# State-space mixer, attention and expert-routed low-rank MLP on sixteen sequences

A Trainium2 kernel in raw Bass, and a series of changes to it. Each change is traced through the code, then its result is given.

The kernel runs three blocks one after another: a mixer that fills `h_dram`, an attention block over eight pairs of sequences, and an MLP block over 128-row tiles. In attention, `visit` calls `body` for pairs 0 to 7 and then once more to drain the pipeline; each call walks nine slots of eight turns, and a unit's scores, transposes and values start in successive slots. Tensor writes PSUM banks, Scalar and Vector copy results out as a high part and a low part, GpSimd scales the probabilities, and Sync issues loads and stores. The four `ht` tiles hold the next pair's rows while Vector works out `mv` and `rstd`; in the last visits they serve as staging for weights and residual rows. Counting semaphores order the engines, and every wait names the number of increments it needs.

## The inputs

The reference program's inputs, by name, type and shape:

~~~text
x: float32 [16, 128, 64, 2]
txt: float32 [16, 77, 1024]
L0_tok_log_dt: float32 [128]
L0_tok_B: float32 [128, 64, 2]
L0_tok_inv_A_real: float32 [128, 64]
L0_tok_A_imag: float32 [128, 64]
L0_attn_Wqkv: float32 [1024, 1088]
L0_attn_Wo: float32 [1024, 1024]
L0_ffn_base_W: float32 [1024, 1024]
L0_ffn_base_b: float32 [1024]
L0_ffn_router_W: float32 [15, 1024]
L0_ffn_router_b: float32 [15]
L0_ffn_A: float32 [8, 16, 1024]
L0_ffn_B: float32 [8, 1024, 16]
L0_ffn_expert_map: int32 [15]
~~~

## The kernel

This version passes the check below. Parts that the changes do not touch are left out, as marked.

~~~python
import math
from contextlib import ExitStack
import numpy as np
import concourse.bass as bass
from concourse import mybir
F32, F32R, I32 = mybir.dt.float32, mybir.dt.float32r, mybir.dt.int32
ALU, ACT, AX = mybir.AluOpType, mybir.ActivationFunctionType, mybir.AxisListType
SEQS, CH, STATES = 16, 128, 64
TXT, DM = 77, 1024
S = CH + TXT
TOK = SEQS * S
HEADS, HD = 32, 32
KC = DM // 128
EXPERTS, RANK, ROUTES = 8, 16, 15
ER = EXPERTS * RANK
EPS = 1e-5
AH = DM // 128
ROUND = 1.5 * 2.0 ** 23
TWO_PI = 6.28318
HCH = 16
MIX_STEPS = CH // HCH
QRING = 3
PAIRS = SEQS // 2
PT = 2 * S
SLOTS = 9
BANKS = 3
GH = 8
UNITS = 8
TILES = [(0, 0, CH), (0, CH, TXT), (1, 0, CH), (1, CH, TXT)]
FULL = TOK // 128
REST = TOK - FULL * 128
ARW = 144
EARLY = 3
TILES_OUT = FULL + 1
LATER = TILES_OUT - EARLY
RSQRT_GUESS = float(0x5F3759DF)
NEWTON = 3
def wait_count(eng, sem, count):
    if isinstance(count, int) and count <= 0:
        return
    eng.wait_ge(sem, count)
# ... lines 42 to 66 left out
RSQRT_LINKS = 1 + 3 * NEWTON
# ... lines 68 to 75 left out
def rsqrt_newton(nc, link, y, v, t):
    for k in range(RSQRT_LINKS):
        link(rsqrt_step(nc, k, y, v, t))
# ... lines 79 to 89 left out
def mixer_block(nc, ctx, io, W):
    def sb(name, shape, dt=F32):
        return ctx.enter_context(nc.sbuf_tensor(name, shape, dt))
    def sem(name):
        return ctx.enter_context(nc.semaphore(name))
# ... lines 95 to 100 left out
    Q = sb("Q", [128, QRING, HCH, 128])
    X, X2 = sb("X", [128, 2, HCH, AH, SEQS]), sb("X2", [128, 2, HCH, AH, SEQS])
    Y = sb("Y", [128, 2, HCH, 128])
    BANKS_STEP = HCH // 4
    ps = [ctx.enter_context(nc.psum_tensor(f"mix_ps{i}", [128, 4, 128], F32)) for i in range(2 * BANKS_STEP)]
# ... lines 106 to 116 left out
    LDT_IAR, BRE, BIM, AIM = par[:, 0:2], par[:, 2], par[:, 3], par[:, 4]
    DT, ARE, RE, TURNS, DRE, DIM_ = (small[:, i] for i in range(6))
# ... lines 119 to 122 left out
    PIECES = KC + 1
    h_rows = io["h_dram"].rearrange("(c s) (a b) -> a c s b", s=S, b=128)
    def piece(dst, k):
        return dst[:, k * DM:(k + 1) * DM]
    STORED_STEP = 16 * AH
    STEPS_LOADS, X_LOADS = 3, 4
    LAST, QUARTERS = MIX_STEPS - 1, 4
    FINE = LAST - 1
    Q_PARTS = FINE + 2 * QUARTERS
    SP_LAST = 2
    scratch = tab[:, 1].rearrange("p h a -> p (h a)")
    st = scratch[:, 0:24].rearrange("p (c a b) -> p c a b", c=2, a=2)
    mvt = scratch[:, 24:28].rearrange("p (c a) -> p c a", c=2)
    rs, rt, ve = (scratch[:, 28 + 2 * i:30 + 2 * i] for i in range(3))
    txt_done = sem("txt_done")
    with nc.Block() as block:
        @block.sync
        def _(sp):
# ... lines 141 to 150 left out
            for step in range(MIX_STEPS):
# ... lines 152 to 159 left out
                if step == FINE:
                    sp.wait_ge(q_ready, Q_PARTS)
                    for c in range(2):
                        sp.dma_start(W["ht"][0:TXT, 2 * c + 1, :], io["txt"][c]).then_inc(W["h_loaded"][2 * c + 1], 16)
                sp.wait_ge(y_copied, step + 1)
                for a in range(AH if step < LAST else SP_LAST):
# ... lines 166 to 168 left out
            for c in range(2):
                sp.dma_start(W["ht"][0:CH, 2 * c, :], io["h_dram"][c * S:c * S + CH, :]).then_inc(W["h_loaded"][2 * c], 16)
            sp.wait_ge(txt_copied, 16)
            sp.wait_ge(w2_copied, 32)
# ... lines 173 to 343 left out
        def _(pe):
            for step in range(MIX_STEPS):
                pe.wait_ge(x_ready, step + 1)
                pe.wait_ge(x2_ready, step + 1)
                if step < FINE:
                    pe.wait_ge(q_ready, step + 1)
                if step >= 2:
                    pe.wait_ge(y_copied, step - 1)
                for j in range(HCH):
                    out = ps[step % 2 * BANKS_STEP + j // 4][:, j % 4, :]
                    if step >= FINE and j % 4 == 0:
                        pe.wait_ge(q_ready, FINE + (step - FINE) * QUARTERS + j // 4 + 1)
                    for x, first in ((X, True), (X2, False)):
                        last = nc.tensor.matmul(out, x[:, step % 2, j].rearrange("p a c -> p (a c)"),
                                                Q[:, step % QRING, j, :], start=first, stop=not first)
                    if j % 4 == 3:
                        last.then_inc(mix_done, 1)
def attention_block(nc, ctx, io, W):
    def sb(name, shape, dt=F32):
        return ctx.enter_context(nc.sbuf_tensor(name, shape, dt))
    def pb(name, shape):
        return ctx.enter_context(nc.psum_tensor(name, shape, F32))
    def sem(name):
        return ctx.enter_context(nc.semaphore(name))
# ... lines 368 to 375 left out
    QR = 3 * HD + 4
# ... lines 377 to 382 left out
    P = sb("P", [128, 2, GH, CH + S])
    nmax, den, rden = (sb(n, [128, 2, 2, 2, 4]) for n in ("nmax", "den", "rden"))
    PTR = sb("PTR", [128, 2, GH, S + TXT])
# ... lines 386 to 409 left out
    SCALE = HD ** -0.5
    STACKS = 3
    MAIN = [("q", 0), ("q", 1), ("q", 2), "kv", ("q", 3), ("q", 4), ("q", 5), ("q", 6), ("q", 7)]
    Q_SLOT = [MAIN.index(("q", k)) for k in range(KC)]
    KV_SLOT = MAIN.index("kv")
    MAIN_BANK = [0, 1, 0, 1, 0, 1, 0, 1, 2]
    VT_BANK = 2
    V_SLOT = 6
    LN_SLOT = SLOTS - 1
    LN_AT, LN_BANK, FIRST_BANK = [0, 1, 3, 4, 6, 8, 10, 12], [0, 1, 0, 1, 1, 1, 1, 1], [i % BANKS for i in range(KC)]
    def ln_chunk(slot, i, after):
        at = (slot - LN_SLOT) % SLOTS * GH + i - after
        return LN_AT.index(at) if at in LN_AT else None
    def ln_pair(p, slot, first, last):
        if slot == LN_SLOT:
            return p + 1 if last is False else None
# ... lines 426 to 430 left out
    SCORE_SLOT = [5, 6, 7, 8, 9, 10, 11, 12]
    def att_unit(slot, lag):
        for back in range(2):
            if slot + back * SLOTS - lag in SCORE_SLOT:
                return back, SCORE_SLOT.index(slot + back * SLOTS - lag)
        return None
    WO_PIECES = len(MAIN)
    WO_RING = 4
    SPLIT_AT = [GH * (n + 1) + 4 + 3 * h for n in range(WO_PIECES - 1) for h in range(2)] + [GH * SLOTS + 1, GH * SLOTS + 3]
    LO_AFTER = 2
    def wo_piece(last, slot, i, after=0):
        turn = GH * slot + i - after + (GH * SLOTS if last is None else 0)
        return SPLIT_AT.index(turn) if last in (True, None) and turn in SPLIT_AT else None
    OUT_FROM, HALVES = 4, 2 * EARLY
    A_HI_AT, A_LO_AT = [0, 12, 28], [2, 14, 30]
    RES_SLOT = [1, 2, 3]
    aT = [[w[:, :, r * 128:(r + 1) * 128] for w in xT] for r in range(2)]
    def out_half(slot, i, after=0):
        at = GH * slot + i - OUT_FROM - after
        return (at // KC, at % KC) if 0 <= at < HALVES * KC else (None, None)
    def part_of(w, n):
# ... lines 452 to 459 left out
    def visit(body):
        def run():
            for p in range(PAIRS):
                body(p, p == 0, p == PAIRS - 1)
            body(PAIRS, False, None)
        return run
    def slots(p, first, last):
        for slot in range(SLOTS):
            def unit(lag, slot=slot):
                found = att_unit(slot, lag)
                if found is None:
                    return None
                back, j = found
                if (back and first) or (not back and last is None):
                    return None
                return (p - back, j)
            yield slot, (MAIN[slot] if last is not None else None), unit(0), unit(1), unit(2)
    with nc.Block() as block:
        @block.sync
        def _(sp):
            def load_h(p, s):
                c, t0, n = TILES[s]
                r0 = p * PT + (c * S + t0)
                sp.dma_start(ht[0:n, s, :], io["h_dram"][bass.ds(r0, n), :]).then_inc(h_loaded[s], 16)
            def stack_q(p, k):
                g, r = k // 2, k % 2
                wait_apart(sp, main_read, SLOTS * p + Q_SLOT[k] + 1, const_loaded, 32)
                wait_count(sp, scores_done, 64 * p + 16 * g - 16)
                for row, src in ((0, q_hi), (HD, q_hi), (2 * HD, q_lo)):
                    sp.dma_start(Qs[row:row + HD, g % 2, 4 * r:4 * r + 4, :].bitcast(F32),
                                 src[:, r, :].bitcast(F32)).then_inc(q_stacked[r], 16)
# ... lines 491 to 495 left out
            def load_wo(n):
# ... lines 497 to 503 left out
                sp.dma_start(wo_stage(n), src).then_inc(wo_loaded[n], 16)
            def load_at(t, par, done):
                sp.dma_start(W["at"][:, par], io["att_dram"].rearrange("(k p) t -> p k t", p=128)[:, :, t * 128:(t + 1) * 128]).then_inc(done, 16)
            def load_res(t):
                sp.dma_start(ht[:, RES_SLOT[t], :], io["h_dram"][t * 128:(t + 1) * 128, :]).then_inc(res_loaded[t], 16)
            def store_res(t):
                sp.wait_ge(half_read, 2 * t + 2)
                sp.dma_start(io["h_dram"][t * 128:(t + 1) * 128, :], ht[:, RES_SLOT[t], :]).then_inc(res_stored, 16)
            def body(p, first, last):
                for slot, main, sj, tj, aj in slots(p, first, last):
                    if slot == 1 and last is False:
                        sp.wait_ge(ln_turned, KC * p + KC)
                        for s in range(4):
                            load_h(p + 1, s)
                    if slot == 1 and last is True:
                        sp.wait_ge(ln_turned, KC * p + KC)
                        for k in range(4):
                            load_wo(k)
                    if last is True and 3 <= slot < 3 + WO_PIECES - WO_RING:
                        load_wo(slot + WO_RING - 3)
                    if last is True and slot == 6:
                        for q in att_stored:
                            sp.wait_ge(q, 16 * 2 * UNITS // 2)
                        for t in range(2):
                            load_at(t, t, ta_loaded[t])
                    if last is True and slot == 8:
                        sp.wait_ge(wo_lo, 12)
                        load_res(0)
                    if last is None and slot == 1:
                        sp.wait_ge(ta_lo, 2)
                        load_at(2, 0, ta_loaded[2])
                        sp.wait_ge(wo_lo, 16)
                        for t in (1, 2):
                            load_res(t)
                    if last is None and slot == 3:
                        store_res(0)
                        sp.wait_ge(ta_lo, 4)
                        load_at(EARLY + 1, 1, W["a_loaded"][1])
                    if last is None and slot == 5:
                        store_res(1)
                        sp.wait_ge(ta_lo, 6)
                        load_at(EARLY, 0, W["a_loaded"][0])
                    if main is not None and slot >= 1 and isinstance(MAIN[slot - 1], tuple):
                        stack_q(p, MAIN[slot - 1][1])
                    if slot == 0 and not first:
                        stack_q(p - 1, 7)
                    if aj is not None:
                        store_att(*aj)
# ... lines 552 to 561 left out
        def _(pe):
            def scores(p, j, i):
                g, b = j // 2, j % 2
                if i == 0:
                    for q in q_stacked:
                        pe.wait_ge(q, 16 * STACKS * (4 * p + g + 1))
                    if j == 0:
                        pe.wait_ge(main_read, SLOTS * p + KV_SLOT + 1)
                    if isinstance(p, int) and p + j == 0:
                        pe.wait_ge(rows_ready, 3)
                n = 64 * p + 8 * j + i
                wait_count(pe, scores_biased, n - 1)
                bank, q = sc[i % 2], Qs[0:QR, g % 2, i, b * S:(b + 1) * S]
                nc.tensor.matmul(bank[:, 0:CH], q[:, 0:CH], Ks[0:QR, g // 2, b, 0:CH], start=True, stop=True)
                nc.tensor.matmul(bank[0:TXT, CH:CH + S + 1], q[:, CH:S], Ks[0:QR, g // 2, b, :],
                                 start=True, stop=True).then_inc(scores_done, 1)
            def turn(p, j, i):
                if i % 4 == 0:
                    pe.wait_ge(probs_ready, 16 * p + 2 * j + i // 4 + 1)
# ... lines 581 to 600 left out
            def three(out, w, cols, i):
                for m, (a, x) in enumerate(((0, 0), (0, 1), (1, 0))):
                    last = nc.tensor.matmul(out, w[a][:, i, cols], xT[x][:, i, :], start=(i == 0 and m == 0),
                                            stop=(i == KC - 1 and m == 2))
                return last
            def turn_ln(p, i):
                banks = banks_of(p)
                if i == 0:
                    pe.wait_ge(xn_ready, 4 * p + 4)
                if banks[i] in banks[:i]:
                    pe.wait_ge(ln_read, KC * p + max(k for k in range(i) if banks[k] == banks[i]) + 1)
                else:
                    wait_count(pe, main_read, SLOTS * p - 2 + banks[i])
                for s, (c, t0, n) in enumerate(TILES):
                    at = c * S + t0
                    last = nc.tensor.transpose(pr[banks[i]][:, at:at + n], ht[0:n, s, i * 128:(i + 1) * 128], ident[0:n, 0:n])
                last.then_inc(ln_turned, 1)
            def turn_v(p):
                wait_apart(pe, main_read, SLOTS * p, const_ready)
                for c in range(2):
                    nc.tensor.transpose(pr[VT_BANK][:, 64 * c:64 * c + HD], vT[96:128, c * S:c * S + CH], ident[96:128, 96:128])
# ... lines 622 to 624 left out
            def main_step(p, slot, what, i):
                if i == 0:
# ... lines 627 to 634 left out
                    else:
                        pe.wait_ge(main_read, SLOTS * p + slot - 1)
                if slot == 0 and i > last_in(banks_of(p), 0):
                    pe.wait_ge(ln_read, KC * p + i + 1)
# ... lines 639 to 643 left out
                if i == KC - 1:
                    last.then_inc(main_done, 1)
            def out_step(half, k):
                t = half // 2
                if k == 0:
                    if half % 2 == 0:
                        pe.wait_ge(ta_lo, 2 * t + 2)
                    if half < 2:
                        pe.wait_ge(wo_lo, (10, 2 * WO_PIECES)[half])
                    if half < BANKS:
                        pe.wait_ge(main_read, SLOTS * PAIRS - 2 + half)
                    else:
                        pe.wait_ge(half_read, half - BANKS + 1)
# ... lines 657 to 660 left out
                if k == KC - 1:
                    last.then_inc(half_done, 1)
            def body(p, first, last):
                for slot, main, sj, tj, aj in slots(p, first, last):
                    for i in range(GH):
                        if sj is not None:
                            scores(*sj, i)
                        turning = tj if i >= 4 else aj
                        if turning is not None:
                            turn(*turning, (i + 4) % GH)
                        if main is not None:
                            main_step(p, slot, main, i)
                        if last is None and out_half(slot, i)[0] is not None:
                            out_step(*out_half(slot, i))
                        chunk, pair = ln_chunk(slot, i, 0), ln_pair(p, slot, first, last)
                        if chunk is not None and pair is not None:
                            turn_ln(pair, chunk)
                        if i == 6 and aj is not None:
                            values(*aj)
# ... lines 680 to 684 left out
        def _(act):
            def exp_head(p, j, i):
# ... lines 687 to 691 left out
                last.then_inc(exp_done, 1)
            def a_hi(t):
                act.wait_ge(ta_loaded[t], 16)
                if t >= 2:
                    act.wait_ge(half_done, 2 * (t - 1))
                nc.scalar.activation(aT[t % 2][0], W["at"][:, t % 2], ACT.Copy).then_inc(ta_hi, 1)
            def hi_ln(p, i):
                act.wait_ge(ln_turned, KC * p + i + 1)
                nc.scalar.activation(xT[0][:, i, :], pr[banks_of(p)[i]][:, 0:PT], ACT.Copy).then_inc(ln_hi, 1)
            def hi_part(p, slot):
                what, src = MAIN[slot], pr[MAIN_BANK[slot]]
                act.wait_ge(main_done, SLOTS * p + slot + 1)
                if what == "kv":
                    wait_count(act, scores_done, 64 * p)
                    if isinstance(p, int) and p == 0:
                        act.wait_ge(rows_ready, 2)
                    for v in range(2):
                        nc.scalar.activation(Ks[0:96, v, :, 0:S], src[0:96, 0:PT].rearrange("p (b t) -> p b t", b=2), ACT.Copy)
                    nc.scalar.activation(vT[96:128, :], src[96:128, 0:PT], ACT.Copy).then_inc(main_hi, 1)
                else:
                    k = what[1]
                    wait_count(act, q_stacked[k % 2], 16 * STACKS * (4 * p + k // 2))
                    nc.scalar.activation(q_hi[:, k % 2, :], src[:, 0:PT], ACT.Copy, scale=-SCALE).then_inc(main_hi, 1)
            def body(p, first, last):
                for slot, main, sj, tj, aj in slots(p, first, last):
                    for i in range(GH):
                        if i == 0 and slot == 0 and not first:
                            hi_part(p - 1, SLOTS - 1)
                        if i == 0 and slot >= 1 and main is not None:
                            hi_part(p, slot - 1)
                        chunk, pair = ln_chunk(slot, i, 1), ln_pair(p, slot, first, last)
                        if chunk is not None and pair is not None:
                            hi_ln(pair, chunk)
                        if sj is not None:
                            exp_head(*sj, i)
                        k = wo_piece(last, slot, i)
                        if k is not None:
                            act.wait_ge(wo_loaded[k // 2], 16)
                            nc.scalar.activation(half_of(part_of(W["wq_hi"], k // 2), k % 2), half_of(wo_stage(k // 2), k % 2),
                                                 ACT.Copy).then_inc(wo_hi, 1)
                        if last is None and GH * slot + i in A_HI_AT:
                            a_hi(A_HI_AT.index(GH * slot + i))
                        if i == 6 and aj is not None:
                            q, j = aj
                            act.wait_ge(av_done, 8 * q + j + 1)
                            wait_count(act, att_stored[j % 2], 16 * (4 * q + j // 2))
                            nc.scalar.activation(att[:, j % 2].rearrange("p c t -> p (c t)"), av[:, 0:2 * S], ACT.Copy).then_inc(att_copied, 1)
            act.wait_ge(const_ready, 1)
            for i in range(KC):
                hi_ln(0, i)
            visit(body)()
        @block.gpsimd
        def _(pool):
            def body(p, first, last):
                for slot, main, sj, tj, aj in slots(p, first, last):
                    for unit, half in ((tj, 1), (sj, 0)):
                        if unit is None:
                            continue
                        q, j = unit
                        pool.wait_ge(recip_done, 16 * q + 2 * j + half + 1)
                        for t, (n, cols) in enumerate(((CH, slice(0, CH)), (TXT, slice(CH, CH + S)))):
                            w = P[0:n, j % 2, 4 * half:4 * half + 4, cols]
                            r = rden[0:n, j % 2, half, t, :].unsqueeze(2).to_broadcast((n, 4, cols.stop - cols.start))
                            lastp = nc.gpsimd.tensor_tensor(w, w, r, ALU.mult)
                        lastp.then_inc(probs_ready, 1)
            nc.gpsimd.memset(Ks[:].bitcast(F32), 0.0).then_inc(rows_ready, 1)
            pool.wait_ge(rows_ready, 1)
            pool.wait_ge(const_loaded, 32)
            pool.wait_ge(xn_ready, 4)
            nc.gpsimd.tensor_copy(Ks[96:100], crow[96:100, 16:16 + 4 * (S + 1)].rearrange("p (v b t) -> p v b t", v=2, b=2)).then_inc(rows_ready, 1)
            nc.gpsimd.tensor_copy(Qs[96:100].rearrange("p s h t -> p (s h) t"),
                                  crow[96:100, 0:16].unsqueeze(2).to_broadcast((4, 16, PT))).then_inc(rows_ready, 1)
            visit(body)()
        RECIP_AT = (5, 2)
        LO_AT, KV_LO_AT = 1, 3
        STATS_AT, RSTD_RATE = 14, 1
        APPLY_AT, APPLY_EVERY = 38, 1
        CHAINS, TEXT_CHAINS = 8 + 4 + 1 + RSQRT_LINKS, 4 + 2
        @block.vector
        def _(dve):
            v = nc.vector
            def bias_head(p, j, i):
                wait_apart(dve, scores_done, 64 * p + 8 * j + i + 1, const_loaded, 32)
                for t, (n, cols, m) in enumerate(((CH, slice(0, CH), slice(CH, 2 * CH)), (TXT, slice(CH, CH + S), slice(0, S)))):
# ... lines 776 to 781 left out
            def copy_turned(p, j, i):
                dve.wait_ge(transposed, 64 * p + 8 * j + i + 1)
                if i == 0:
                    wait_count(dve, av_done, 8 * p + j - 1)
                v.tensor_copy(PTR[:, j % 2, i, :], pt[i % 2][:, 0:S + TXT]).then_inc(pT_copied, 1)
            def a_lo(t, half):
                dve.wait_ge(ta_hi, t + 1)
                v.tensor_tensor(half_of(aT[t % 2][1], half), half_of(W["at"][:, t % 2], half), half_of(aT[t % 2][0], half).bitcast(F32),
                                ALU.subtract).then_inc(ta_lo, 1)
            def add_half(half):
                t, cols = half // 2, slice(512 * (half % 2), 512 * (half % 2) + 512)
                dve.wait_ge(half_done, half + 1)
                dve.wait_ge(res_loaded[t], 16)
                v.tensor_tensor(ht[:, RES_SLOT[t], cols], pr[half % BANKS][:, 0:512], ht[:, RES_SLOT[t], cols], ALU.add).then_inc(half_read, 1)
            def lo_ln(p, i):
                dve.wait_ge(ln_hi, KC * p + i + 1)
                v.tensor_tensor(xT[1][:, i, :], pr[banks_of(p)[i]][:, 0:PT], xT[0][:, i, :].bitcast(F32), ALU.subtract).then_inc(ln_read, 1)
            def lo_part(p, slot):
                what, src = MAIN[slot], pr[MAIN_BANK[slot]]
                dve.wait_ge(main_hi, SLOTS * p + slot + 1)
                if what == "kv":
                    rows = src[HD:2 * HD, 0:PT].rearrange("p (b t) -> p b t", b=2)
# ... lines 804 to 807 left out
                else:
                    k = what[1]
                    v.scalar_tensor_tensor(out=q_lo[:, k % 2, :], in0=src[:, 0:PT], scalar=-SCALE,
                                           in1=q_hi[:, k % 2, :].bitcast(F32), op0=ALU.mult, op1=ALU.subtract).then_inc(main_read, 1)
            def copy_v(p):
                dve.wait_ge(vt_turned, p + 1)
# ... lines 814 to 827 left out
            def ln_rstd(step, link):
                link.wait()
                if step == 0:
                    link.issued(v.tensor_scalar(veps[:], mv[:, :, 1], EPS, None, ALU.add))
                else:
                    link.issued(rsqrt_step(nc, step - 1, rstd[:], veps[:], rtmp[:]))
            def ln_apply(p, s, link, tiles=1):
                n = TILES[s][2]
                if s == 0:
                    link.wait()
                v.tensor_scalar(ht[0:n, s, :], ht[0:n, s, :], mv[0:n, s, 0:1], rstd[0:n, s:s + 1],
                                ALU.subtract, ALU.mult).then_inc(xn_ready, tiles)
            def body(p, first, last):
                link = Chain(dve, chain, CHAINS * (p + 1) - TEXT_CHAINS if last is False else 0, const_ready)
                for slot, main, sj, tj, aj in slots(p, first, last):
                    for i in range(GH):
# ... lines 844 to 855 left out
                        if k is not None:
                            dve.wait_ge(wo_hi, k + 1)
                            hi, lo = (half_of(part_of(W[w], k // 2), k % 2) for w in ("wq_hi", "wq_lo"))
                            v.tensor_tensor(lo, half_of(wo_stage(k // 2), k % 2), hi.bitcast(F32), ALU.subtract).then_inc(wo_lo, 1)
                        for half in range(2):
                            if last is None and GH * slot + i - half in A_LO_AT:
# ... lines 862 to 868 left out
                        if last is False:
                            turn = GH * slot + i
                            if STATS_AT <= turn < STATS_AT + 12:
                                ln_stats(p + 1, turn - STATS_AT, link)
                            for step in range(RSQRT_LINKS + 1):
                                if turn == STATS_AT + 12 + step // RSTD_RATE:
                                    ln_rstd(step, link)
                            for s in range(4):
                                if turn == APPLY_AT + APPLY_EVERY * s:
                                    ln_apply(p + 1, s, link)
                        turning = tj if i >= 4 else aj
                        if turning is not None:
                            copy_turned(*turning, (i + 4) % GH)
            v.memset(den[:], 1.0)
            v.memset(mv[:], 1.0)
            for bank in pt:
# ... lines 885 to 898 left out
def mlp_block(nc, ctx, io, W):
    def sb(name, shape, dt=F32):
        return ctx.enter_context(nc.sbuf_tensor(name, shape, dt))
    def pb(name):
        return ctx.enter_context(nc.psum_tensor(name, [128, 512], F32))
    def sem(name):
        return ctx.enter_context(nc.semaphore(name))
    ident = W["ident"]
    PIECES = KC + 2
    COLS = ARW + DM
    TURN_AT = 5
    CHUNKS = [(0, 390), (390, 780), (780, COLS)]
# ... lines 911 to 916 left out
    RESIDUAL_AFTER = 6
# ... lines 918 to 937 left out
    ar_ps, z_ps = base_ps[0], pb("zp")
    OUT_AT = [(max(lo, ARW) - lo, slice(max(lo, ARW) - ARW, hi - ARW)) for lo, hi in CHUNKS]
    const_loaded, w_loaded = sem("mlp_const_loaded"), [sem(f"w2_loaded{i}") for i in range(PIECES)]
    hi_split, lo_split = sem("w2_hi_done"), sem("w2_lo_done")
    r_loaded = [sem("r_loaded0"), sem("r_loaded1")]
    a_hi, a_lo, wo_done, wo_read = sem("a_hi"), sem("a_lo"), sem("wo_done"), sem("wo_read")
    x_ready, biased = sem("x2_ready"), sem("h2_biased")
    xT_done, xT_hi, xT_lo = sem("x2T_done"), sem("x2T_hi_done"), sem("x2T_lo_done")
    ar_done, logits_ready, exp_ready, z_ready = sem("ar_done"), sem("logits_ready"), sem("router_exp"), sem("z_ready")
    zT_done, zT_hi, zT_lo = sem("zT_done"), sem("zT_hi_done"), sem("zT_lo_done")
    base_done, first_read, out_ready, setup, chain = sem("base_done"), sem("b0_read"), sem("out_ready"), sem("mlp_setup"), sem("mlp_chain")
    out_stored = [sem("out_stored0"), sem("out_stored1")]
    def visit(eng, body):
        size = lambda u: 0 if u > FULL else (REST if u == LATER - 1 else 128)
        pairs = (LATER - 3) // 2
        for u in range(2):
            body(u, u % 2, u // 2, 128, 128, 128)
        with eng.Fori(1, pairs) as i:
            for par in range(2):
                body(i * 2 + par, par, i, 128, 128, 128)
        for u in range(2 * pairs, FULL + 1):
            body(u, u % 2, u // 2, size(u), size(u + 1), size(u + 2))
    def attends(u):
        return not isinstance(u, int) or u < LATER
# ... lines 962 to 967 left out
    with nc.Block() as block:
        @block.sync
        def _(sp):
            def load_att(t, par, n):
                wait_count(sp, a_lo, t - 1)
                sp.dma_start(at[:, par, :, 0:n], io["att_dram"].rearrange("(k p) t -> p k t", p=128)[:, :, bass.ds(row0(t), n)]).then_inc(a_loaded[par], 16)
            def load_res(t, par, n):
                sp.dma_start(rows(t, par)[0:n, :], io["h_dram"][bass.ds(row0(t), n), :]).then_inc(r_loaded[par], 16)
            srcs = [io["base_dram"][k * 128:(k + 1) * 128, :] for k in range(KC)]
            srcs += [io["arw_dram"][:, k * KC // 2:(k + 1) * KC // 2, :] for k in range(2)]
            load_res(0, 0, 128)
            for k in range(PIECES):
                sp.dma_start(raw(k), srcs[k]).then_inc(w_loaded[k], 16)
            load_res(1, 1, 128)
            sp.dma_start(base_b, io["base_b"].partition_broadcast(128)).then_inc(const_loaded, 16)
            sp.dma_start(rout_b[:], io["router_b"].partition_broadcast(128)).then_inc(const_loaded, 16)
            sp.dma_start(emap[:], io["expert_map"].partition_broadcast(128)).then_inc(const_loaded, 16)
            def body(t, par, half_t, n, n1, n2):
                if n2 and attends(t + 2):
                    load_att(t + 2, par, n2)
                if n2 and not attends(t + 2):
                    if t + 2 == FULL:
                        sp.wait_ge(out_stored[par], 16 * half_t)
                    else:
                        sp.wait_ge(a_lo, t + 1)
                    load_res(t + 2, par, n2)
                sp.wait_ge(out_ready, t + 1)
                sp.dma_start(io["out"][bass.ds(row0(t), n), :], rows(t, par)[0:n, :]).then_inc(out_stored[par], 16)
                if n2 and attends(t + 2):
                    sp.wait_ge(out_stored[par], 16 * half_t + 16)
                    load_res(t + 2, par, n2)
            visit(sp, body)
            sp.wait_ge(out_stored[0], 16 * ((FULL + 2) // 2))
            sp.wait_ge(out_stored[1], 16 * ((FULL + 1) // 2))
        @block.tensor
        def _(pe):
            def three(bank, n, lhs, w, cols, K, start=True, stop=True, between=None, between_at=KC // 2, reopen=False):
                for k in range(K):
                    if k == between_at and between is not None:
                        between()
                    for m, (a, b) in enumerate(((0, 0), (0, 1), (1, 0))):
                        last = nc.tensor.matmul(bank[0:n, 0:cols.stop - cols.start], lhs[a][:, k, 0:n], w[b][:, k, cols],
                                                start=(start and k == 0 and m == 0), stop=(stop and k == K - 1 and m == 2),
                                                skip_group_check=reopen)
                return last
            def turn_z(t, n):
                pe.wait_ge(z_ready, t + 1)
                nc.tensor.transpose(z_ps[:, 0:n], z[0:n, :], ident[0:n, 0:n]).then_inc(zT_done, 1)
            def attn_out(t, par, n, between=None):
                a = [w[:, par] for w in aT]
                pe.wait_ge(a_lo, t + 1)
                wait_count(pe, wo_read, t)
                three(wo_ps[0], n, a, wo, slice(0, 512), KC)
                if between is not None:
                    between()
                three(wo_ps[1], n, a, wo, slice(512, 1024), KC).then_inc(wo_done, 1)
            def transpose_x(t, n, half):
                if half == 0:
                    pe.wait_ge(x_ready, t + 1)
                    wait_count(pe, xT_lo, 2 * t)
                for q in range(4):
                    last = nc.tensor.transpose(x_ps[half][:, 128 * q:128 * q + n], xn[0:n, (4 * half + q) * 128:(4 * half + q + 1) * 128], ident[0:n, 0:n])
                last.then_inc(xT_done, 1)
            def body(t, par, half_t, n, n1, n2):
                first = isinstance(t, int) and t == 0
                pe.wait_ge(xT_lo, 2 * t + 1)
                if first:
                    pe.wait_ge(lo_split, PIECES)
                wait_count(pe, first_read, t)
                three(base_ps[0], n, xT, w2, slice(*CHUNKS[0]), KC, between=lambda: pe.wait_ge(xT_lo, 2 * t + 2)).then_inc(ar_done, 1)
                ahead = n1 and not first and attends(t + 1)
                def turns():
                    if not ahead:
                        turn_z(t, n)
                    if n1:
                        transpose_x(t + 1, n1, 0)
                if ahead:
                    attn_out(t + 1, 1 - par, n1, between=lambda: turn_z(t, n))
                wait_count(pe, out_ready, t)
                three(base_ps[1], n, xT, w2, slice(*CHUNKS[1]), KC, stop=False)
                three(base_ps[2], n, xT, w2, slice(*CHUNKS[2]), KC, stop=False, between_at=TURN_AT, between=turns)
                if n1:
                    transpose_x(t + 1, n1, 1)
                pe.wait_ge(zT_lo, t + 1)
                zz = [q[:, 0:n].unsqueeze(1) for q in zT]
                for i, (bank, (at_col, cols)) in enumerate(zip(base_ps, OUT_AT)):
                    three(bank[:, at_col:at_col + cols.stop - cols.start], n, zz, wB, cols, 1, start=False, reopen=(i == 0)).then_inc(base_done, 1)
            attn_out(0, 0, 128)
            attn_out(1, 1, 128)
            transpose_x(0, 128, 0)
            transpose_x(0, 128, 1)
            visit(pe, body)
        @block.scalar
        def _(act):
            def x_hi(t, n):
                for half in range(2):
                    act.wait_ge(xT_done, 2 * t + half + 1)
                    src = x_ps[half][:, :].rearrange("p (q t) -> p q t", q=4)[:, :, 0:n]
                    nc.scalar.activation(xT[0][:, 4 * half:4 * half + 4, 0:n], src, ACT.Copy).then_inc(xT_hi, 1)
            def a_split(half_t, t, par, n):
                act.wait_ge(a_loaded[par], 16 * half_t + 16)
                wait_count(act, wo_done, t - 1)
                nc.scalar.activation(aT[0][:, par, :, 0:n], at[:, par, :, 0:n], ACT.Copy).then_inc(a_hi, 1)
            def body(t, par, half_t, n, n1, n2):
                act.wait_ge(logits_ready, t + 1)
                nc.scalar.activation(ex[0:n], lg[0:n], ACT.Exp, bias=nm[0:n, 0:1], accum_out=dn[0:n, 0:1]).then_inc(exp_ready, 1)
                act.wait_ge(zT_done, t + 1)
                nc.scalar.activation(zT[0][:, 0:n], z_ps[:, 0:n], ACT.Copy).then_inc(zT_hi, 1)
                if n2 and attends(t + 2):
                    a_split(half_t + 1, t + 2, par, n2)
                if n1:
                    x_hi(t + 1, n1)
            a_split(0, 0, 0, 128)
            a_split(0, 1, 1, 128)
            for k in range(PIECES):
                act.wait_ge(w_loaded[k], 16)
                nc.scalar.activation(w2_part(w_hi, k), raw(k), ACT.Copy).then_inc(hi_split, 1)
            x_hi(0, 128)
            visit(act, body)
        @block.gpsimd
        def _(pool):
            def add_bias(t, par, n):
                pool.wait_ge(x_ready, t + 1)
                nc.gpsimd.tensor_tensor(rows(t, par)[0:n, :], rows(t, par)[0:n, :], base_b[0:n, :], ALU.add).then_inc(biased, 1)
            def body(t, par, half_t, n, n1, n2):
                if n1:
                    add_bias(t + 1, 1 - par, n1)
            pool.wait_ge(const_loaded, 48)
            add_bias(0, 0, 128)
            visit(pool, body)
        LINKS = (5 + RSQRT_LINKS) + 9
        @block.vector
        def _(dve):
            v = nc.vector
            def residual_ln(t, par, half_t, n, link):
                dve.wait_ge(r_loaded[par], 16 * half_t + 16)
                if attends(t):
                    dve.wait_ge(wo_done, t + 1)
                    link.done(v.tensor_tensor(h2[0:n, par, 0:512], wo_ps[0][0:n, :], h2[0:n, par, 0:512], ALU.add))
                    v.tensor_tensor(h2[0:n, par, 512:1024], wo_ps[1][0:n, :], h2[0:n, par, 512:1024], ALU.add).then_inc(wo_read, 1)
                    dve.wait_ge(wo_read, t + 1)
                x = rows(t, par)
                link.done(v.bn_stats(stats[0:n, 0, :], x[0:n, 0:512]))
                link.done(v.bn_stats(stats[0:n, 1, :], x[0:n, 512:1024]), apart=True)
                link.done(v.bn_aggr(mv[0:n, :], stats[0:n].rearrange("p a b -> p (a b)")))
                link.done(v.tensor_scalar(veps[0:n], mv[0:n, 1:2], EPS, None, ALU.add))
                rsqrt_newton(nc, link.done, rstd[0:n], veps[0:n], rtmp[0:n])
                wait_count(dve, xT_done, 2 * t)
                v.tensor_scalar(xn[0:n, :], x[0:n, :], mv[0:n, 0:1], rstd[0:n, 0:1], ALU.subtract, ALU.mult).then_inc(x_ready, 1)
            def att_lo(t, par, n):
                dve.wait_ge(a_hi, t + 1)
                v.tensor_tensor(aT[1][:, par, :, 0:n], at[:, par, :, 0:n], aT[0][:, par, :, 0:n].bitcast(F32), ALU.subtract).then_inc(a_lo, 1)
            def x_lo(t, n, half):
                dve.wait_ge(xT_hi, 2 * t + half + 1)
                src = x_ps[half][:, :].rearrange("p (q t) -> p q t", q=4)[:, :, 0:n]
                c = slice(4 * half, 4 * half + 4)
                v.tensor_tensor(xT[1][:, c, 0:n], src, xT[0][:, c, 0:n].bitcast(F32), ALU.subtract).then_inc(xT_lo, 1)
            def add_base(t, par, n, i):
                at_col, cols = OUT_AT[i]
# ... lines 1127 to 1146 left out
            def body(t, par, half_t, n, n1, n2):
                fewer = 0 if attends(t) else t + 1 - LATER
                link = Chain(dve, chain, LINKS * t + (5 + RSQRT_LINKS) - fewer, setup)
                rows_first = n1 and ((isinstance(t, int) and t == 0) or not attends(t + 1))
                if rows_first:
                    residual_ln(t + 1, 1 - par, half_t + par, n1, link)
                router(t, n, link)
                dve.wait_ge(zT_hi, t + 1)
                v.tensor_tensor(zT[1][:, 0:n], z_ps[:, 0:n], zT[0][:, 0:n].bitcast(F32), ALU.subtract).then_inc(zT_lo, 1)
                if n1 and not rows_first:
                    residual_ln(t + 1, 1 - par, half_t + par, n1, link)
                if n1:
                    x_lo(t + 1, n1, 0)
                dve.wait_ge(biased, t + 1)
                add_base(t, par, n, 0).then_inc(first_read, 1)
                if n1:
                    x_lo(t + 1, n1, 1)
                add_base(t, par, n, 1)
                add_base(t, par, n, 2).then_inc(out_ready, 1)
                if n2 and attends(t + 2):
                    att_lo(t + 2, par, n2)
            first = Chain(dve, setup)
            att_lo(0, 0, 128)
            att_lo(1, 1, 128)
            for k in range(PIECES):
                dve.wait_ge(hi_split, k + 1)
                v.tensor_tensor(w2_part(w_lo, k), raw(k), w2_part(w_hi, k).bitcast(F32), ALU.subtract).then_inc(lo_split, 1)
                if k == RESIDUAL_AFTER:
                    residual_ln(0, 0, 0, 128, Chain(dve, chain))
# ... lines 1176 to 1183 left out
def build(nc, io):
    with ExitStack() as whole:
        W = {"ident": whole.enter_context(nc.sbuf_tensor("ident", [128, 128], F32))}
        W["ht"] = whole.enter_context(nc.sbuf_tensor("ht", [128, 4, DM], F32))
        W["h_loaded"] = [whole.enter_context(nc.semaphore(f"h_loaded{i}")) for i in range(4)]
        for n in ("wq_hi", "wq_lo"):
            W[n] = whole.enter_context(nc.sbuf_tensor(n, [128, (KC + 1) * DM], F32R))
        with ExitStack() as ctx:
            mixer_block(nc, ctx, io, W)
        W["at"] = whole.enter_context(nc.sbuf_tensor("at", [128, 2, KC, 128], F32))
        W["a_loaded"] = [whole.enter_context(nc.semaphore(f"a_loaded{i}")) for i in range(2)]
# ... lines 1195 to 1229 left out
def kernel(**inputs):
# ... lines 1231 to 1257 left out
    for name, a in laid.items():
        a = np.ascontiguousarray(a)
        arrays[f"in_{name}"] = a
        io[name] = nc.dram_tensor(f"in_{name}", a.shape, mybir.dt.from_np(a.dtype), kind="ExternalInput").ap()
    io["h_dram"] = nc.dram_tensor("h_dram", (TOK, DM), F32, kind="Internal").ap()
    io["att_dram"] = nc.dram_tensor("att_dram", (DM, TOK), F32, kind="Internal").ap()
    io["wqkv_dram"] = nc.dram_tensor("wqkv_dram", (128, (KC + 1) * DM), F32, kind="Internal").ap()
    io["base_dram"] = nc.dram_tensor("base_dram", (DM, DM), F32, kind="Internal").ap()
    io["arw_dram"] = nc.dram_tensor("arw_dram", (128, KC, ARW), F32, kind="Internal").ap()
    io["out"] = nc.dram_tensor("out_0", (TOK, DM), F32, kind="ExternalOutput").ap()
# ... lines 1268 to 1271 left out
~~~

## The check

Each version is built for the chip and then run in the instruction-level simulator with its race detector on. The run must end, and the outputs must be finite and agree with the reference within bounds. A version can fail by a data race (a PSUM bank conflict among them), a semaphore race, a deadlock, NaN or inf, wrong values, a read of memory that it has not written, or a refusal by the build. The simulator fills memory that was never written with NaN and refuses most reads of bytes that still belong to an earlier tile.

## Change 1, to the kernel above

~~~diff
--- before.py
+++ after.py
@@ -442,7 +442,7 @@
         turn = GH * slot + i - after + (GH * SLOTS if last is None else 0)
         return SPLIT_AT.index(turn) if last in (True, None) and turn in SPLIT_AT else None
     OUT_FROM, HALVES = 4, 2 * EARLY
-    A_HI_AT, A_LO_AT = [0, 12, 28], [2, 14, 30]
+    A_HI_AT, A_LO_AT = [0, 12, 28], [1, 14, 30]
     RES_SLOT = [1, 2, 3]
     aT = [[w[:, :, r * 128:(r + 1) * 128] for w in xT] for r in range(2)]
     def out_half(slot, i, after=0):
@@ -530,18 +530,18 @@
                         sp.wait_ge(wo_lo, 12)
                         load_res(0)
                     if last is None and slot == 1:
-                        sp.wait_ge(ta_lo, 2)
+                        sp.wait_ge(ta_lo, 1)
                         load_at(2, 0, ta_loaded[2])
                         sp.wait_ge(wo_lo, 16)
                         for t in (1, 2):
                             load_res(t)
                     if last is None and slot == 3:
                         store_res(0)
-                        sp.wait_ge(ta_lo, 4)
+                        sp.wait_ge(ta_lo, 2)
                         load_at(EARLY + 1, 1, W["a_loaded"][1])
                     if last is None and slot == 5:
                         store_res(1)
-                        sp.wait_ge(ta_lo, 6)
+                        sp.wait_ge(ta_lo, 3)
                         load_at(EARLY, 0, W["a_loaded"][0])
                     if main is not None and slot >= 1 and isinstance(MAIN[slot - 1], tuple):
                         stack_q(p, MAIN[slot - 1][1])
~~~

This change moves the first entry of `A_LO_AT` from 2 to 1 and lowers the sync engine's three `ta_lo` waits from 2, 4 and 6 to 1, 2 and 3. Two things are to be checked: whether `load_at(2, 0, ...)` starts only after both `a_lo` halves have read `W["at"][:, 0]`, and whether `load_at(EARLY, 0, ...)` starts only after tile 2 has been fully read there.

Each `a_lo` half adds one to `ta_lo`, so a tile adds two, and `sp.wait_ge(ta_lo, 1)` alone covers only half 0 of tile 0. In the final visit Vector issues the halves at turns 1 and 2, and `copy_turned` for head 7 of unit (7, 2) at turn 3, on a queue that the Trainium skill's PSUM page calls strict FIFO. `values(*aj)` consumes that head's `PTR`, and Scalar's copy into `att` waits for `av_done` at 8 * 7 + 2 + 1 = 59. Sync calls `store_att` for unit (7, 2) in slot 0. That store takes Scalar's copy, and the skill's DMA page puts a DMA's waits on the issuing sequencer. Sync therefore reaches `load_at(2, 0, ta_loaded[2])` in slot 1 behind both reads.

Tile 1 is read at turns 14 and 15, and slot 2's store of unit (7, 4), whose heads 4 to 7 Vector copies at turns 16 to 19, precedes `load_at(EARLY + 1, 1, W["a_loaded"][1])` in slot 3. Tile 2 is read at turns 30 and 31. Slot 4's `aj` is unit (7, 6), whose heads 4 to 7 Vector copies at turns 32 to 35. Its `att` copy waits for `av_done` at 63, and its store precedes slot 5, where `load_at(EARLY, 0, W["a_loaded"][0])` stands. Tile 2 is fully read by then.

Verdict: it passes the check.

Result: the version passed the check.

## Change 2, to the kernel above

~~~diff
--- before.py
+++ after.py
@@ -129,7 +129,7 @@
     LAST, QUARTERS = MIX_STEPS - 1, 4
     FINE = LAST - 1
     Q_PARTS = FINE + 2 * QUARTERS
-    SP_LAST = 2
+    SP_LAST = 5
     scratch = tab[:, 1].rearrange("p h a -> p (h a)")
     st = scratch[:, 0:24].rearrange("p (c a b) -> p c a b", c=2, a=2)
     mvt = scratch[:, 24:28].rearrange("p (c a) -> p c a", c=2)
@@ -436,7 +436,7 @@
         return None
     WO_PIECES = len(MAIN)
     WO_RING = 4
-    SPLIT_AT = [GH * (n + 1) + 4 + 3 * h for n in range(WO_PIECES - 1) for h in range(2)] + [GH * SLOTS + 1, GH * SLOTS + 3]
+    SPLIT_AT = [GH * (n + 1) + 4 + 3 * h for n in range(WO_PIECES - 1) for h in range(2)] + [GH * SLOTS + 4, GH * SLOTS + 7]
     LO_AFTER = 2
     def wo_piece(last, slot, i, after=0):
         turn = GH * slot + i - after + (GH * SLOTS if last is None else 0)
@@ -740,11 +740,21 @@
             for i in range(KC):
                 hi_ln(0, i)
             visit(body)()
+        APPLY_AT = [(5, 1), (5, 0), (6, 0), (7, 0)]
+        CHAINS, TEXT_CHAINS = 8 + 4 + 1 + RSQRT_LINKS, 4 + 2
         @block.gpsimd
         def _(pool):
+            def apply_ln(p, s):
+                n = TILES[s][2]
+                if s == 0:
+                    pool.wait_ge(chain, CHAINS * (p + 1) - TEXT_CHAINS)
+                nc.gpsimd.tensor_scalar(ht[0:n, s, :], ht[0:n, s, :], mv[0:n, s, 0:1], rstd[0:n, s:s + 1],
+                                        ALU.subtract, ALU.mult).then_inc(xn_ready, 1)
             def body(p, first, last):
                 for slot, main, sj, tj, aj in slots(p, first, last):
                     for unit, half in ((tj, 1), (sj, 0)):
+                        if last is False and (slot, half) in APPLY_AT:
+                            apply_ln(p + 1, APPLY_AT.index((slot, half)))
                         if unit is None:
                             continue
                         q, j = unit
@@ -765,8 +775,6 @@
         RECIP_AT = (5, 2)
         LO_AT, KV_LO_AT = 1, 3
         STATS_AT, RSTD_RATE = 14, 1
-        APPLY_AT, APPLY_EVERY = 38, 1
-        CHAINS, TEXT_CHAINS = 8 + 4 + 1 + RSQRT_LINKS, 4 + 2
         @block.vector
         def _(dve):
             v = nc.vector
@@ -873,9 +881,6 @@
                             for step in range(RSQRT_LINKS + 1):
                                 if turn == STATS_AT + 12 + step // RSTD_RATE:
                                     ln_rstd(step, link)
-                            for s in range(4):
-                                if turn == APPLY_AT + APPLY_EVERY * s:
-                                    ln_apply(p + 1, s, link)
                         turning = tj if i >= 4 else aj
                         if turning is not None:
                             copy_turned(*turning, (i + 4) % GH)
@@ -941,6 +946,7 @@
     hi_split, lo_split = sem("w2_hi_done"), sem("w2_lo_done")
     r_loaded = [sem("r_loaded0"), sem("r_loaded1")]
     a_hi, a_lo, wo_done, wo_read = sem("a_hi"), sem("a_lo"), sem("wo_done"), sem("wo_read")
+    first_hi, first_lo = sem("first_hi"), sem("first_lo")
     x_ready, biased = sem("x2_ready"), sem("h2_biased")
     xT_done, xT_hi, xT_lo = sem("x2T_done"), sem("x2T_hi_done"), sem("x2T_lo_done")
     ar_done, logits_ready, exp_ready, z_ready = sem("ar_done"), sem("logits_ready"), sem("router_exp"), sem("z_ready")
@@ -1015,9 +1021,13 @@
                 nc.tensor.transpose(z_ps[:, 0:n], z[0:n, :], ident[0:n, 0:n]).then_inc(zT_done, 1)
             def attn_out(t, par, n, between=None):
                 a = [w[:, par] for w in aT]
-                pe.wait_ge(a_lo, t + 1)
+                first = isinstance(t, int) and t == 0
+                if first:
+                    pe.wait_ge(first_lo, 1)
+                else:
+                    pe.wait_ge(a_lo, t + 1)
                 wait_count(pe, wo_read, t)
-                three(wo_ps[0], n, a, wo, slice(0, 512), KC)
+                three(wo_ps[0], n, a, wo, slice(0, 512), KC, between=(lambda: pe.wait_ge(a_lo, 1)) if first else None)
                 if between is not None:
                     between()
                 three(wo_ps[1], n, a, wo, slice(512, 1024), KC).then_inc(wo_done, 1)
@@ -1064,6 +1074,9 @@
                     act.wait_ge(xT_done, 2 * t + half + 1)
                     src = x_ps[half][:, :].rearrange("p (q t) -> p q t", q=4)[:, :, 0:n]
                     nc.scalar.activation(xT[0][:, 4 * half:4 * half + 4, 0:n], src, ACT.Copy).then_inc(xT_hi, 1)
+            def a_first(half, done):
+                k = slice(half * KC // 2, (half + 1) * KC // 2)
+                nc.scalar.activation(aT[0][:, 0, k, :], at[:, 0, k, :], ACT.Copy).then_inc(done, 1)
             def a_split(half_t, t, par, n):
                 act.wait_ge(a_loaded[par], 16 * half_t + 16)
                 wait_count(act, wo_done, t - 1)
@@ -1077,7 +1090,9 @@
                     a_split(half_t + 1, t + 2, par, n2)
                 if n1:
                     x_hi(t + 1, n1)
-            a_split(0, 0, 0, 128)
+            act.wait_ge(a_loaded[0], 16)
+            a_first(0, first_hi)
+            a_first(1, a_hi)
             a_split(0, 1, 1, 128)
             for k in range(PIECES):
                 act.wait_ge(w_loaded[k], 16)
@@ -1114,6 +1129,10 @@
                 rsqrt_newton(nc, link.done, rstd[0:n], veps[0:n], rtmp[0:n])
                 wait_count(dve, xT_done, 2 * t)
                 v.tensor_scalar(xn[0:n, :], x[0:n, :], mv[0:n, 0:1], rstd[0:n, 0:1], ALU.subtract, ALU.mult).then_inc(x_ready, 1)
+            def lo_first(half, ready, done):
+                k = slice(half * KC // 2, (half + 1) * KC // 2)
+                dve.wait_ge(ready, 1)
+                v.tensor_tensor(aT[1][:, 0, k, :], at[:, 0, k, :], aT[0][:, 0, k, :].bitcast(F32), ALU.subtract).then_inc(done, 1)
             def att_lo(t, par, n):
                 dve.wait_ge(a_hi, t + 1)
                 v.tensor_tensor(aT[1][:, par, :, 0:n], at[:, par, :, 0:n], aT[0][:, par, :, 0:n].bitcast(F32), ALU.subtract).then_inc(a_lo, 1)
@@ -1166,7 +1185,8 @@
                 if n2 and attends(t + 2):
                     att_lo(t + 2, par, n2)
             first = Chain(dve, setup)
-            att_lo(0, 0, 128)
+            lo_first(0, first_hi, first_lo)
+            lo_first(1, a_hi, a_lo)
             att_lo(1, 1, 128)
             for k in range(PIECES):
                 dve.wait_ge(hi_split, k + 1)
~~~

This change moves the LayerNorm apply from Vector to GpSimd, retimes two weight splits, raises `SP_LAST`, and halves the MLP's first attention split. Two things are to be checked: whether `apply_ln`, waiting on `chain` alone, is ordered after every earlier conflicting access, the Pool's own included, and whether Vector rewrites `mv` and `rstd` only after `apply_ln` has read them.

The first `apply_ln` is `apply_ln(1, 0)` in visit 0, slot 5. It waits for `chain` at 23 * 2 - 6 = 40; Vector's link starts at 17 and pair 1 adds 23, so Vector's writes are covered. On the Pool, the instruction just before is the copy into `Qs[96:100]`, the third increment of `rows_ready`, and the Pool has waited for `rows_ready` only up to 1. Vector's links fill turns 14 to 36. Tensor's `pe.wait_ge(rows_ready, 3)` stands at the first scores, turn 40, and Scalar's kv wait asks for 2, so `chain` reaches 40 without the third increment.

The copy starts at partition 96 and the apply at partition 0, so one block of partitions can fall to different Q7 cores. The Trainium skill's GPSIMD page says consecutive Pool instructions are no barrier between cores.

Vector's next statistics need rows loaded after `ln_turned` 16, whose transposes wait for `xn_ready` 8, so `mv` and `rstd` are safe. The Pool's own two instructions remain unordered on partitions 96 upward.

Verdict: it fails with a data race.

Result: the version failed with a data race.

~~~text
RaceCondition: Serialization hazard (Pool instruction with Q7 core 0 reading SBUF partitions 96-111 then Pool instruction with Q7 core 6 reading SBUF partitions 96-111): the earlier instruction is Pool instruction #7 and engine Pool is only synchronized with Pool instructions through #6 when the current instruction issues; two Q7 cores both reading, or both writing, the same 16 SBUF partitions at the same time can corrupt data and hang the Pool engine (seen on trn2 hardware). Make the Pool engine wait for the earlier instruction's completion before it issues the current one.
Earlier instruction:
I-10518 :  PL TensorCopy out=[dt.float32r@Qs_set+629760:[[6560, 4], [1, 6560]]] in=[dt.float32@crow_set+80640:[[840, 4], [1, 16], [0, 410]]]  update:S[rows_ready]++1
Current instruction:
[cut]
~~~

## Change 3, to the kernel above

~~~diff
--- before.py
+++ after.py
@@ -129,7 +129,7 @@
     LAST, QUARTERS = MIX_STEPS - 1, 4
     FINE = LAST - 1
     Q_PARTS = FINE + 2 * QUARTERS
-    SP_LAST = 2
+    SP_LAST = 5
     scratch = tab[:, 1].rearrange("p h a -> p (h a)")
     st = scratch[:, 0:24].rearrange("p (c a b) -> p c a b", c=2, a=2)
     mvt = scratch[:, 24:28].rearrange("p (c a) -> p c a", c=2)
@@ -436,7 +436,7 @@
         return None
     WO_PIECES = len(MAIN)
     WO_RING = 4
-    SPLIT_AT = [GH * (n + 1) + 4 + 3 * h for n in range(WO_PIECES - 1) for h in range(2)] + [GH * SLOTS + 1, GH * SLOTS + 3]
+    SPLIT_AT = [GH * (n + 1) + 4 + 3 * h for n in range(WO_PIECES - 1) for h in range(2)] + [GH * SLOTS + 4, GH * SLOTS + 7]
     LO_AFTER = 2
     def wo_piece(last, slot, i, after=0):
         turn = GH * slot + i - after + (GH * SLOTS if last is None else 0)
@@ -740,11 +740,22 @@
             for i in range(KC):
                 hi_ln(0, i)
             visit(body)()
+        APPLY_AT = [(5, 1), (5, 0), (6, 0), (7, 0)]
+        CHAINS, TEXT_CHAINS = 8 + 4 + 1 + RSQRT_LINKS, 4 + 2
         @block.gpsimd
         def _(pool):
+            def apply_ln(p, s):
+                n = TILES[s][2]
+                if s == 0:
+                    pool.wait_ge(rows_ready, 3)
+                    pool.wait_ge(chain, CHAINS * (p + 1) - TEXT_CHAINS)
+                nc.gpsimd.tensor_scalar(ht[0:n, s, :], ht[0:n, s, :], mv[0:n, s, 0:1], rstd[0:n, s:s + 1],
+                                        ALU.subtract, ALU.mult).then_inc(xn_ready, 1)
             def body(p, first, last):
                 for slot, main, sj, tj, aj in slots(p, first, last):
                     for unit, half in ((tj, 1), (sj, 0)):
+                        if last is False and (slot, half) in APPLY_AT:
+                            apply_ln(p + 1, APPLY_AT.index((slot, half)))
                         if unit is None:
                             continue
                         q, j = unit
@@ -765,8 +776,6 @@
         RECIP_AT = (5, 2)
         LO_AT, KV_LO_AT = 1, 3
         STATS_AT, RSTD_RATE = 14, 1
-        APPLY_AT, APPLY_EVERY = 38, 1
-        CHAINS, TEXT_CHAINS = 8 + 4 + 1 + RSQRT_LINKS, 4 + 2
         @block.vector
         def _(dve):
             v = nc.vector
@@ -873,9 +882,6 @@
                             for step in range(RSQRT_LINKS + 1):
                                 if turn == STATS_AT + 12 + step // RSTD_RATE:
                                     ln_rstd(step, link)
-                            for s in range(4):
-                                if turn == APPLY_AT + APPLY_EVERY * s:
-                                    ln_apply(p + 1, s, link)
                         turning = tj if i >= 4 else aj
                         if turning is not None:
                             copy_turned(*turning, (i + 4) % GH)
@@ -941,6 +947,7 @@
     hi_split, lo_split = sem("w2_hi_done"), sem("w2_lo_done")
     r_loaded = [sem("r_loaded0"), sem("r_loaded1")]
     a_hi, a_lo, wo_done, wo_read = sem("a_hi"), sem("a_lo"), sem("wo_done"), sem("wo_read")
+    first_hi, first_lo = sem("first_hi"), sem("first_lo")
     x_ready, biased = sem("x2_ready"), sem("h2_biased")
     xT_done, xT_hi, xT_lo = sem("x2T_done"), sem("x2T_hi_done"), sem("x2T_lo_done")
     ar_done, logits_ready, exp_ready, z_ready = sem("ar_done"), sem("logits_ready"), sem("router_exp"), sem("z_ready")
@@ -1015,9 +1022,13 @@
                 nc.tensor.transpose(z_ps[:, 0:n], z[0:n, :], ident[0:n, 0:n]).then_inc(zT_done, 1)
             def attn_out(t, par, n, between=None):
                 a = [w[:, par] for w in aT]
-                pe.wait_ge(a_lo, t + 1)
+                first = isinstance(t, int) and t == 0
+                if first:
+                    pe.wait_ge(first_lo, 1)
+                else:
+                    pe.wait_ge(a_lo, t + 1)
                 wait_count(pe, wo_read, t)
-                three(wo_ps[0], n, a, wo, slice(0, 512), KC)
+                three(wo_ps[0], n, a, wo, slice(0, 512), KC, between=(lambda: pe.wait_ge(a_lo, 1)) if first else None)
                 if between is not None:
                     between()
                 three(wo_ps[1], n, a, wo, slice(512, 1024), KC).then_inc(wo_done, 1)
@@ -1064,6 +1075,9 @@
                     act.wait_ge(xT_done, 2 * t + half + 1)
                     src = x_ps[half][:, :].rearrange("p (q t) -> p q t", q=4)[:, :, 0:n]
                     nc.scalar.activation(xT[0][:, 4 * half:4 * half + 4, 0:n], src, ACT.Copy).then_inc(xT_hi, 1)
+            def a_first(half, done):
+                k = slice(half * KC // 2, (half + 1) * KC // 2)
+                nc.scalar.activation(aT[0][:, 0, k, :], at[:, 0, k, :], ACT.Copy).then_inc(done, 1)
             def a_split(half_t, t, par, n):
                 act.wait_ge(a_loaded[par], 16 * half_t + 16)
                 wait_count(act, wo_done, t - 1)
@@ -1077,7 +1091,9 @@
                     a_split(half_t + 1, t + 2, par, n2)
                 if n1:
                     x_hi(t + 1, n1)
-            a_split(0, 0, 0, 128)
+            act.wait_ge(a_loaded[0], 16)
+            a_first(0, first_hi)
+            a_first(1, a_hi)
             a_split(0, 1, 1, 128)
             for k in range(PIECES):
                 act.wait_ge(w_loaded[k], 16)
@@ -1114,6 +1130,10 @@
                 rsqrt_newton(nc, link.done, rstd[0:n], veps[0:n], rtmp[0:n])
                 wait_count(dve, xT_done, 2 * t)
                 v.tensor_scalar(xn[0:n, :], x[0:n, :], mv[0:n, 0:1], rstd[0:n, 0:1], ALU.subtract, ALU.mult).then_inc(x_ready, 1)
+            def lo_first(half, ready, done):
+                k = slice(half * KC // 2, (half + 1) * KC // 2)
+                dve.wait_ge(ready, 1)
+                v.tensor_tensor(aT[1][:, 0, k, :], at[:, 0, k, :], aT[0][:, 0, k, :].bitcast(F32), ALU.subtract).then_inc(done, 1)
             def att_lo(t, par, n):
                 dve.wait_ge(a_hi, t + 1)
                 v.tensor_tensor(aT[1][:, par, :, 0:n], at[:, par, :, 0:n], aT[0][:, par, :, 0:n].bitcast(F32), ALU.subtract).then_inc(a_lo, 1)
@@ -1166,7 +1186,8 @@
                 if n2 and attends(t + 2):
                     att_lo(t + 2, par, n2)
             first = Chain(dve, setup)
-            att_lo(0, 0, 128)
+            lo_first(0, first_hi, first_lo)
+            lo_first(1, a_hi, a_lo)
             att_lo(1, 1, 128)
             for k in range(PIECES):
                 dve.wait_ge(hi_split, k + 1)
~~~

This change moves the LayerNorm apply to GpSimd behind waits on `rows_ready` and `chain`, retimes two weight splits, raises `SP_LAST`, and halves the MLP's first attention split. Two things are to be checked: whether `mv` and `rstd` keep their values until `apply_ln` has read them, and whether `attn_out` reads each half of tile 0 in `aT` only after `first_lo` or `a_lo` covers it.

`apply_ln(1, s)` runs in visit 0 from slot 5. `pool.wait_ge(rows_ready, 3)` holds it until the Pool's own copy into `Qs[96:100]` is complete on every core, and `chain` must reach 23 * 2 - 6 = 40, which is Vector's start of 17 plus pair 1's 23 links. The next writers of `mv` and `rstd` work on pair 2's rows. Sync issues `load_h(2, s)` only after `ln_turned` reaches 8 * 1 + 8 = 16, and those transposes wait for `xn_ready` at 4 * 1 + 4 = 8. Pair 0 supplies four, so 8 needs all four Pool completions. The values outlive their reads.

With `KC` at 8, `a_first` and `lo_first` split tile 0 into chunks 0 to 3 and 4 to 7. Half 0 passes through `first_hi` to `first_lo`, half 1 through `a_hi` to `a_lo`. `attn_out(0, ...)` waits for `first_lo` at 1 before chunk 0, and `between` waits for `a_lo` at 1 when `k` is 4. The second `three` follows both waits. Tile 1 keeps `a_lo` at 2, so each half is covered.

Verdict: it passes the check.

Result: the version passed the check.
